# A change to a kernel

A Trainium2 kernel in raw Bass for eight cores. Each change is traced through the code before it is run; then its result is given, and at the end why.

## The inputs

From the reference program:

~~~python
kernel_name = 'mk_xattn_ffn_d2_seqx_r8_2c94a7'
~~~

The reference program's inputs, by name, type and shape, before any split over the cores:

~~~text
x: float32 [32, 128, 128]
ctx_1024: float32 [32, 128, 128]
L0_xattn_Wq: float32 [128, 128]
L0_xattn_bq: float32 [128]
L0_xattn_Wk: float32 [128, 128]
L0_xattn_bk: float32 [128]
L0_xattn_Wv: float32 [128, 128]
L0_xattn_bv: float32 [128]
L0_xattn_Wo: float32 [128, 128]
L0_xattn_bo: float32 [128]
L0_ffn_clip_x: float32 [1]
L0_ffn_clip_down: float32 [1]
L0_ffn_w_gate: float32 [352, 128]
L0_ffn_w_up: float32 [352, 128]
L0_ffn_w_down: float32 [128, 352]
L1_xattn_Wq: float32 [128, 128]
L1_xattn_Wk: float32 [128, 128]
L1_xattn_Wv: float32 [128, 128]
L1_xattn_bv: float32 [128]
L1_xattn_Wo: float32 [128, 128]
L1_xattn_bo: float32 [128]
L1_ffn_gate_w: float32 [16, 128]
L1_ffn_expert_bias: float32 [16]
L1_ffn_w1: float32 [16, 128, 128]
L1_ffn_w2: float32 [16, 128, 128]
L1_ffn_w3: float32 [16, 128, 128]
L1_ffn_sw1: float32 [128, 128]
L1_ffn_sw2: float32 [128, 128]
L1_ffn_sw3: float32 [128, 128]
~~~

## The kernel

This version passes the check below. Parts that the changes do not touch are left out, as marked.

~~~python
from contextlib import ExitStack, contextmanager
import concourse.bass as bass
from concourse import mybir
F32 = mybir.dt.float32
F16 = mybir.dt.float16
BF16 = mybir.dt.bfloat16
ALU = mybir.AluOpType
ACT = mybir.ActivationFunctionType
AX = mybir.AxisListType
P = 128
B = 32
S = 128
D = 128
H = 16
DK = D // H
HG = 4
NG = H // HG
CB = 4
CT = CB * S
NC = B // CB
CORES = 8
OWN = NC // CORES
OB = B // CORES
# ... lines 24 to 27 left out
E = 16
TOPK = 4
R = HG * DK
MROW = 3 * R
# ... lines 32 to 37 left out
EPS = 1e-5
# ... lines 39 to 41 left out
BIG = 1e30
LOSCALE = 2048.0
# ... lines 44 to 51 left out
def build(nc, x, ctxT, w, consts, outT):
    ds = bass.ds
    with ExitStack() as top:
        def sb(name, shape, dt=F32):
            return top.enter_context(nc.sbuf_tensor(name, shape, dt))
        def sem(name):
            return top.enter_context(nc.semaphore(name))
        X = sb("X", [P, B, D])
        XOWN = sb("XOWN", [P, OB, D])
        STATS = sb("STATS", [P, 2, B, 6])
        MV0, MV1 = sb("MV0", [P, B, 2]), sb("MV1", [P, B, 2])
        CMX = sb("CMX", [P, NC])
        MEAN = sb("MEAN", [P, OB])
        RSTD = sb("RSTD", [P, OB])
        VAR, NWS = sb("VAR", [P, OB]), sb("NWS", [P, OB])
        CONST = sb("CONST", [P, 3, CB])
        packed = sb("packed", [P, PACKED])
        identf = packed[:, 0:P]
# ... lines 70 to 78 left out
        onesf = sb("onesf", [P, P])
# ... lines 80 to 82 left out
        HL = sb("HL", [P, 2, 4, CT], F16)
# ... lines 84 to 89 left out
        HOWN = sb("HOWN", [P, NI, CT])
        EXPERTS = E + 1
        n_w = EXPERTS * D
        w_hi, w_lo = (sb(f"experts_{part}", [P, 3 * n_w], F16) for part in ("hi", "lo"))
        SEL = sb("SEL", [P, E, P], F16)
        GW = sb("GW", [P, E])
        EB = sb("EB", [P, E])
        sel_col = sb("sel_col", [P, E])
        PS = top.enter_context(nc.psum_tensor("PS", [P, 8 * 512], F32))
        bank = [PS[:, n * 512:(n + 1) * 512] for n in range(8)]
        def chunk_root(dve, moments, b, step):
            nc.vector.tensor_copy(MEAN[:, :], moments[:, b:b + CB, 0])
            nc.vector.tensor_scalar(VAR[:, :], moments[:, b:b + CB, 1], EPS, None, ALU.add).then_inc(step, 1)
            dve.wait_ge(step, 2)
            nc.vector.tensor_tensor(NWS[:, :], RSTD[:, :], RSTD[:, :], ALU.mult).then_inc(step, 1)
            dve.wait_ge(step, 3)
            nc.vector.scalar_tensor_tensor(NWS[:, :], NWS[:, :], -0.5, VAR[:, :], ALU.mult, ALU.mult).then_inc(step, 1)
# ... lines 107 to 112 stand in the diff
        q_hi, q_lo, k_hi, k_lo = range(4)
        RING_V = 3
        V_SLOT1 = NC % RING_V
        def k_stores(scratch, u):
            rows = scratch.rearrange("(m n d) t -> m d n t", n=3, d=DK)
            return [(rows[:, :, n, :], HL[:, u, part, :]) for n, part in ((0, k_hi), (2, k_hi), (1, k_lo))]
        def q_stores(scratch, u):
            rows = scratch.rearrange("(m n d) t -> m d n t", n=3, d=DK)
            return [(rows[:, :, n, :], HL[:, u, part, :]) for n, part in ((0, q_hi), (1, q_hi), (2, q_lo))]
        def k_loads(scratch, u):
            return [(KP[u][0:MROW, :, :], scratch.rearrange("(g r) t -> r g t", g=NG))]
        def q_loads(scratch, u):
            rows = scratch.rearrange("(g h r) t -> h r g t", g=NG, h=HG)
            step = MROW // HG
            return [(QD[u][step * h:step * (h + 1), :, h, :], rows[h]) for h in range(HG)]
        K_PIECE, V_PIECE, XT_PIECE, Q_PIECE = range(4)
# ... lines 129 to 135 stand in the diff
            nb = B if first else OB
            chunks = nb // CB
            TL = 3 if first else OB
            if first:
                PIECES = [(4 * c + p - (5 if c else 9), c, p) for c in range(chunks) for p in range(4)]
                PIECES += [(4 * chunks + p - 5, chunks, p) for p in (K_PIECE, V_PIECE)]
            else:
                PIECES = []
            order = {(c, p): n for n, (_, c, p) in enumerate(PIECES)}
# ... lines 145 to 154 left out
            LAST = nb + TL + 3
# ... lines 156 to 167 left out
            with ExitStack() as own:
                def osb(name, shape, dt=F32):
                    return own.enter_context(nc.sbuf_tensor(f"{name}{L}", shape, dt))
                XN = osb("XN", [P, 2, CB, D])
# ... lines 172 to 211 left out
                with nc.Block() as block:
# ... lines 213 to 290 left out
                    def _(pool):
                        count = [0]
                        def link(ins):
                            count[0] += 1
                            ins.then_inc(pstep, 1)
                            pool.wait_ge(pstep, count[0])
                        def normalise(which, moments, aggregated, c, out, done):
                            b = slice(c * CB, (c + 1) * CB)
                            full = [P, CB, D]
                            var, mean = moments[:, b, 1], moments[:, b, 0]
                            v, r = NWT[:, which, 0, :], NWT[:, which, 1, :]
                            pool.wait_ge(aggregated, (c + 1) * CB)
                            link(nc.gpsimd.tensor_tensor(v, var, CONST[:, 0, :], ALU.add))
                            link(nc.gpsimd.tensor_tensor(r, v, CONST[:, 1, :], ALU.pow))
                            link(nc.gpsimd.tensor_tensor(v, v, r, ALU.mult))
                            link(nc.gpsimd.tensor_tensor(v, v, r, ALU.mult))
                            link(nc.gpsimd.tensor_tensor(v, v, CONST[:, 1, :], ALU.mult))
                            link(nc.gpsimd.tensor_tensor(v, v, CONST[:, 2, :], ALU.add))
                            link(nc.gpsimd.tensor_tensor(r, r, v, ALU.mult))
                            link(nc.gpsimd.tensor_tensor(out, X[:, b, :], mean.unsqueeze(2).to_broadcast(full), ALU.subtract))
                            nc.gpsimd.tensor_tensor(out, out, r.unsqueeze(2).to_broadcast(full), ALU.mult).then_inc(done, 1)
# ... lines 312 to 325 left out
                        def split_weights(n):
                            a, b = (("w1", "sw1"), ("w3", "sw3"), ("w2", "sw2"))[n]
                            hi, lo = (part[:, n * n_w:(n + 1) * n_w] for part in (w_hi, w_lo))
# ... lines 329 to 332 left out
                        def load_weights(n):
# ... lines 334 to 336 left out
                            raw = w_raw[:, :].rearrange("p (e i) -> p e i", i=D)
                            pool.dma_start(raw[:, 0:E, :], w[a]).then_inc(w_in, 16)
                            pool.dma_start(raw[:, E, :], w[b]).then_inc(w_in, 16)
                        if first:
# ... lines 341 to 354 left out
                                    if s == 7 + 8 * n:
                                        split_weights(n)
                            own_power(pool, last_root)
# ... lines 358 to 363 stand in the diff
                            n = order[c, p]
                            u = q_slot(c)
                            out = piece_bank(c, p)
                            if not first or n >= 4 and (c, p) != (1, V_PIECE):
                                wait(pe, kept, n)
                                wait(pe, low, sum(order[cp] < n for cp in LOWS))
                            if first and (c, p) == (1, V_PIECE):
                                pe.wait_ge(kept, order[0, XT_PIECE] + 1)
# ... lines 372 to 375 left out
                            weights = 1 if not first or c == chunks else 0
# ... lines 377 to 387 left out
                        def scores(b, half):
                            c = b // CB
                            u, tok = q_slot(c), slice(b % CB * S, (b % CB + 1) * S)
                            at = max_bank(b, half)
# ... lines 392 to 486 left out
                        for s in range(START, LAST):
# ... lines 488 to 490 left out
                            if first and 0 <= s < TL:
                                warm(WARM_FILL)
                            if not first and alive(s):
                                warm(WARM_STEP)
                            if alive(t_):
# ... lines 496 to 501 stand in the diff
                                turn_maxima(s - 1)
                            if alive(o):
                                product_v(o)
# ... lines 505 to 514 left out
                            if first and s == LAST - 1:
                                pe.wait_ge(maxed, 2 * nb)
# ... lines 517 to 521 left out
                            if alive(t_):
                                scores_T(t_, 3)
                            if alive(o - 1):
# ... lines 525 to 530 stand in the diff
                            u = q_slot(c)
                            weights = 1 if not first or c == chunks else 0
                            act.wait_ge(piece_mm, order[c, p] + 1)
                            src = piece_bank(c, p)
                            if p == XT_PIECE:
                                ins = nc.scalar.copy(XNT[:, u, :], src)
                            if p in (K_PIECE, Q_PIECE):
                                part, bias = (k_hi, 1) if p == K_PIECE else (q_hi, 0)
                                if first and c >= 2:
                                    if p == K_PIECE:
                                        act.wait_ge(stored_k[u], 48 * (c // 2))
                                        act.wait_ge(spread, c - 1)
# ... lines 543 to 617 left out
                    def _(dve):
# ... lines 619 to 625 left out
                        def make_low(c, p):
                            weights = 1 if not first or c == chunks else 0
                            u = q_slot(c)
                            part, bias = (k_hi, 1) if p == K_PIECE else (q_hi, 0)
                            dve.wait_ge(kept, order[c, p] + 1)
                            nc.vector.scalar_tensor_tensor(HL[:, u, part + 1, :], piece_bank(c, p), bqk[:, weights, bias:bias + 1],
                                                           HL[:, u, part, :], ALU.add, ALU.subtract).then_inc(low, 1)
# ... lines 633 to 641 left out
                        def normalise(b):
                            dve.wait_ge(turned, b + 1)
                            wait(dve, of_turned, b - 1)
                            out = bank[6][:, 0:2 * S].rearrange("p (h v) -> p h v", v=HV)
                            nc.vector.reciprocal(REC[:, b % 2, :].unsqueeze(2), out[:, :, DK:DK + 1]).then_inc(recd, 1)
                            dve.wait_ge(recd, b + 1)
                            nc.vector.tensor_tensor(OQ[:, b % 2, :].rearrange("p (h d) -> p h d", d=DK), out[:, :, 0:DK],
                                                    REC[:, b % 2, :].unsqueeze(2).to_broadcast([P, H, DK]),
                                                    ALU.mult).then_inc(normed, 1)
# ... lines 651 to 690 left out
                        for s in range(START, LAST):
# ... lines 692 to 694 left out
                            if s == (START + OB if first else nb):
                                wait(dve, maxed, 0 if first else 2 * nb)
                                nc.vector.memset(bank[4][:, 0:2 * S], 0.0).then_inc(otz, 1)
# ... lines 698 to 709 left out
                            for b in stats_step.get(s, []):
                                moments_in(b)
                                if b == OB - 1:
                                    dve.wait_ge(agg0, OB)
# ... lines 714 to 719 stand in the diff
                            for c, p in at_step.get(s, []):
                                if (c, p) in low_order:
                                    make_low(c, p)
# ... lines 723 to 728 left out
                        if first:
# ... lines 730 to 735 left out
                            dve.wait_ge(agg1, nb)
# ... lines 737 to 761 left out
        ones_set, padded, made = sem("ones_set"), sem("short_tiles_padded"), sem("bias_operands_made")
# ... lines 763 to 777 left out
        def prepare_vector(dve):
            nc.vector.memset(CONST[:, 0, :], EPS)
            nc.vector.memset(CONST[:, 1, :], -0.5)
            nc.vector.memset(CONST[:, 2, :], 1.5)
            nc.vector.memset(onesf[:, :], 1.0).then_inc(const_made, 1)
            nc.vector.memset(WR[ROWS[-1]:P, NI - 1:2 * NI:NI, :], 0.0).then_inc(padded, 1)
        def prepare_biases(dve):
            dve.wait_ge(packed_in, 16 * len(packed_loads))
# ... lines 786 to 794 stand in the diff
                ins = nc.vector.tensor_scalar(BVW[:, L, :], identf, 0.0, bvc[:, L:L + 1], ALU.mult, ALU.add)
            ins.then_inc(made, 1)
        def prepare_pool(pool, root):
# ... lines 798 to 805 left out
            pool.wait_ge(root, 2)
            nc.gpsimd.memset(KP[1][MROW:MROW + 1, :, :], MSCALE).then_inc(rows_set[1], 1)
            pool.wait_ge(rows_set[1], 1)
        def ffn_weights_vector(dve):
            count = [0]
            def link(ins):
                count[0] += 1
                ins.then_inc(chain, 1)
# ... lines 814 to 835 left out
            def round_down():
                link(nc.vector.tensor_scalar(WDR[:, :], WDR[:, :], ISW[:, 2 * NI:], MAGIC, ALU.mult, ALU.add))
            def clip_tiles():
                linked()
                nc.vector.tensor_scalar(WR[:, :, :], WR[:, :, :], MAGIC, QMAX, ALU.subtract, ALU.min).then_inc(quantised, 1)
            def clip_down():
                nc.vector.tensor_scalar(WDR[:, :], WDR[:, :], MAGIC, QMAX, ALU.subtract, ALU.min).then_inc(quantised, 1)
# ... lines 843 to 856 stand in the diff
                link(nc.vector.tensor_scalar(SIG[:, :], SIG[:, :], 1.0, None, ALU.add))
            def sigmoid():
                linked()
                link(nc.vector.reciprocal(SIG[:, :], SIG[:, :]))
            return [largest, largest_down, scales, inverses, round_tiles(0), round_tiles(1), round_down, clip_tiles,
                    clip_down, diagonal, select_columns, select(0), select(1), sigmoid_sum, sigmoid]
        def ffn_weights_tensor(pe):
# ... lines 864 to 871 left out
            nc.tensor.matmul(bank[5][:, D:2 * D], onesf[:, :], sd_diag[:, :], start=True, stop=True).then_inc(w_turned, 1)
# ... lines 873 to 879 left out
        def ffn():
            LAST_TILE = NI - 1
            TURN, MUL = 1, 2
            RING = 4
            up_bank = bank[2:2 + RING]
            with ExitStack() as own:
                def osb(name, shape, dt=F32):
                    return own.enter_context(nc.sbuf_tensor(name, shape, dt))
# ... lines 888 to 901 left out
                turned, xq = sem("x_turned"), sem("x_integers")
                gate_mm, up_mm, silu = sem("gate_mm"), sem("up_mm"), sem("silu_done")
# ... lines 904 to 927 left out
                with nc.Block() as block:
# ... lines 929 to 931 left out
                        def link(ins):
                            count[0] += 1
                            ins.then_inc(step, 1)
                            dve.wait_ge(step, count[0])
# ... lines 936 to 1047 left out
                        def gate_up(*which):
                            def stage(n):
                                for i in which:
                                    m, rows = n * NI + i, ROWS[i]
                                    if i == 0:
                                        pe.wait_ge(xq, n + 1)
                                    if m >= 2:
                                        pe.wait_ge(silu, m - 1)
                                    nc.tensor.matmul(bank[m % 2][0:rows, :], WGT[:, 0, P * i:P * i + rows], XQ[:, n % 2, :],
                                                     start=True, stop=True).then_inc(gate_mm, 1)
                                    up_read(pe, m - RING)
                                    nc.tensor.matmul(up_bank[m % RING][0:rows, :], WGT[:, 1, P * i:P * i + rows],
                                                     XQ[:, n % 2, :], start=True, stop=True).then_inc(up_mm, 1)
                            return stage
# ... lines 1062 to 1077 left out
                    def _(act):
                        def round_input(n):
                            if n >= 2:
                                act.wait_ge(turned, n - 1)
                            xn = XOWN[:, :, :] if n < OWN else X[:, n * CB:(n + 1) * CB, :]
# ... lines 1083 to 1088 left out
                        def gate_silu(*which):
                            def stage(n):
                                for i in which:
                                    m, rows = n * NI + i, ROWS[i]
                                    act.wait_ge(gate_mm, m + 1)
# ... lines 1094 to 1096 left out
                                    if i == LAST_TILE:
                                        act.wait_ge(up_mm, m + 1)
                                        product_done(act, m - 2 * NI)
                                        nc.scalar.copy(UL[0:rows, n % 2, :], up_bank[m % RING][0:rows, :]).then_inc(up_kept, 1)
# ... lines 1101 to 1108 left out
                        nc.scalar.activation(HQ[:, 1, :], HOWN[:, 1, :], ACT.Copy, bias=-MAGIC).then_inc(h_ints, 1)
        W1, W3, W2 = ([part[:, n * n_w:(n + 1) * n_w].rearrange("p (e i) -> p e i", i=D) for part in (w_hi, w_lo)]
                      for n in range(3))
        def moe():
# ... lines 1113 to 1137 stand in the diff
                HH, HL = (osb(n, [P, SLOTS, TOK], F16) for n in ("HH", "HLE"))
                YT = osb("YT", [P, TOK])
                xn, turned, x_kept, x_hi, x_lo = (sem(f"m_{n}") for n in ("normed", "turned", "xt_kept", "x_hi", "x_lo"))
                logits, chain, ex = sem("m_logits"), sem("router_chain"), sem("router_exp")
# ... lines 1142 to 1217 stand in the diff
                            down_mm(j)
                    @block.scalar
                    def _(act):
                        def make_silu(j):
                            act.wait_ge(gate_mm, j + 1)
                            if j >= 2:
# ... lines 1224 to 1249 stand in the diff
                        act.wait_ge(yk, 1)
                        act.dma_start(outT, YT[:, :]).then_inc(stored, 16)
# ... lines 1252 to 1259 stand in the diff
                            make_low(nc.gpsimd, j).then_inc(hid_lo, 1)
                    @block.vector
                    def _(dve):
                        count = [0]
                        def link(ins):
                            count[0] += 1
                            ins.then_inc(chain, 1)
                            dve.wait_ge(chain, count[0])
                        def make_product(j):
                            dve.wait_ge(up_mm, j + 1)
                            dve.wait_ge(silu, j + 1)
                            if j >= RING:
                                dve.wait_ge(hid, j - RING + 1)
                            nc.vector.tensor_tensor(HU[:, j % RING, :], bank[2 + j % 2][:, :], SL[:, j % 2, :],
                                                    ALU.mult).then_inc(product, 1)
                        def gate(j):
# ... lines 1276 to 1301 stand in the diff
                        link(nc.vector.memset(T8[:, :, TOPK:], -BIG))
# ... lines 1303 to 1341 stand in the diff
        ffn()
        layer(1)
        moe()
def kernel(**inputs):
# ... lines 1346 to 1351 left out
    hidden = i[:, None] <= i[None, :]
    hidden[0, 0] = False
# ... lines 1354 to 1373 left out
    for core in range(CORES):
# ... lines 1375 to 1382 left out
    outT = nc.dram_tensor("outT", (D, OB * S), F32, kind="ExternalOutput").ap()
# ... lines 1384 to 1388 left out
~~~

## The check

Each version is built for the chip and then run in the instruction-level simulator with its race detector on. The run must end, and the outputs must be finite and agree with the reference within bounds. A version can fail by a data race, a semaphore race, a deadlock, NaN or inf, wrong values, a read of memory that it has not written, or a refusal by the build. The simulator fills memory that was never written with NaN and refuses most reads of bytes that still belong to an earlier tile.

## Change 1, to the kernel above

~~~diff
--- before.py
+++ after.py
@@ -107,6 +107,24 @@
             dve.wait_ge(step, 4)
             nc.vector.scalar_tensor_tensor(RSTD[:, :], NWS[:, :], 1.5, RSTD[:, :], ALU.add, ALU.mult).then_inc(step, 1)
             dve.wait_ge(step, 5)
+        def begin_root(moments, b, batches, step):
+            nc.vector.tensor_copy(MEAN[:, batches], moments[:, b + batches.start:b + batches.stop, 0])
+            nc.vector.tensor_scalar(VAR[:, batches], moments[:, b + batches.start:b + batches.stop, 1], EPS, None,
+                                    ALU.add).then_inc(step, 1)
+        def part_power(pool, batches, step):
+            pool.wait_ge(step, 1)
+            nc.gpsimd.tensor_tensor(RSTD[:, batches], VAR[:, batches], CONST[:, 1, batches], ALU.pow).then_inc(step, 1)
+        def finish_root(dve, batches, step):
+            r, v, n = RSTD[:, batches], VAR[:, batches], NWS[:, batches]
+            dve.wait_ge(step, 2)
+            nc.vector.tensor_tensor(n, r, r, ALU.mult).then_inc(step, 1)
+            dve.wait_ge(step, 3)
+            nc.vector.scalar_tensor_tensor(n, n, -0.5, v, ALU.mult, ALU.mult).then_inc(step, 1)
+            dve.wait_ge(step, 4)
+            nc.vector.scalar_tensor_tensor(r, n, 1.5, r, ALU.add, ALU.mult).then_inc(step, 1)
+            dve.wait_ge(step, 5)
+        EARLY, FINAL = slice(0, OB - 1), slice(OB - 1, OB)
+        early_root, final_root = sem("early_root_moe"), sem("final_root_moe")
         def own_power(pool, step):
             pool.wait_ge(step, 1)
             nc.gpsimd.tensor_tensor(RSTD[:, :], VAR[:, :], CONST[:, 1, :], ALU.pow).then_inc(step, 1)
@@ -129,7 +147,7 @@
         WEIGHTS_FROM = B - 1
         LEAD = 11
         WARM_START, WARM_FILL, WARM_FFN, WARM_DOWN, WARM_L1, WARM_MOE = 10, 3, 5, 7, 9, 5
-        WARM_AFTER_DOWN, WARM_STEP = 11, 1
+        WARM_AFTER_DOWN, WARM_STEP, WARM_TAIL, WARM_HEAD = 11, 1, 2, 2
         def layer(L):
             t = f"L{L}"
             first = L == 0
@@ -358,6 +376,7 @@
                         else:
                             own_power(pool, root)
                             add_bias(0)
+                            part_power(pool, EARLY, early_root)
                     @block.tensor
                     def _(pe):
                         def piece(c, p):
@@ -496,6 +515,8 @@
                                 scores_T(t_, 0)
                             if alive(o - 2):
                                 project_out(o - 2)
+                            if not first and o == nb:
+                                warm(WARM_TAIL, bank[5][:, 0:P])
                             if alive(t_):
                                 scores_T(t_, 1)
                             if alive(s - 1) and not late(s):
@@ -525,6 +546,8 @@
                                 turn_normed(o - 1)
                             if alive(o):
                                 turn_out(o)
+                            if not first and o >= nb - 1:
+                                warm(2 * WARM_TAIL if s == LAST - 1 else WARM_TAIL, bank[5][:, 0:P])
                     @block.scalar
                     def _(act):
                         def keep_piece(c, p):
@@ -714,6 +737,12 @@
                                     normalise_own()
                             if alive(o - 2):
                                 moments_out(o - 2)
+                            if not first and o - 2 == OB - 2:
+                                dve.wait_ge(agg1, OB - 1)
+                                begin_root(MV1, 0, EARLY, early_root)
+                            if not first and o - 2 == OB - 1:
+                                dve.wait_ge(agg1, OB)
+                                begin_root(MV1, 0, FINAL, final_root)
                             for c in range(chunks + 1 if first else 0):
                                 if s == (4 * c - 4 if c > 1 else (-8, TL)[c]):
                                     spread_k(c)
@@ -786,9 +815,9 @@
             for L in range(2):
                 ins = nc.vector.tensor_scalar(BVW[:, L, :], identf, 0.0, bvc[:, L:L + 1], ALU.mult, ALU.add)
             ins.then_inc(made, 1)
-        def warm(matmuls):
+        def warm(matmuls, at=bank[7][:, 3 * P:4 * P]):
             for _ in range(matmuls):
-                nc.tensor.matmul(bank[7][:, 3 * P:4 * P], onesf[:, :], onesf[:, :], start=True, stop=True)
+                nc.tensor.matmul(at, onesf[:, :], onesf[:, :], start=True, stop=True)
         def prepare_biases(dve):
             dve.wait_ge(packed_in, 16 * len(packed_loads))
             for L in range(2):
@@ -843,14 +872,14 @@
             def diagonal():
                 nc.vector.tensor_scalar(sd_diag[:, :], identf, SW[:, 2 * NI:], None, ALU.mult).then_inc(sd_made, 1)
             def select_columns():
-                link(nc.vector.scalar_tensor_tensor(sel_col[:, :], identf[:, E:2 * E], 1.0 / LOSCALE,
-                                                    identf[:, 0:E], ALU.mult, ALU.add))
+                link(nc.vector.tensor_tensor(sel_col[:, :], identf[:, E:2 * E], identf[:, 0:E], ALU.add))
             def select(part):
                 def stage():
                     if part == 0:
                         linked()
                     e = slice(part * E // 2, (part + 1) * E // 2)
-                    nc.vector.tensor_copy(SEL[:, e, :], sel_col[:, e].unsqueeze(2).to_broadcast([P, E // 2, P]))
+                    nc.vector.tensor_scalar(SEL[:, e, :], sel_col[:, e].unsqueeze(2).to_broadcast([P, E // 2, P]),
+                                            1.0 / LOSCALE, None, ALU.mult)
                 return stage
             def sigmoid_sum():
                 dve.wait_ge(expd, 1)
@@ -1113,25 +1142,32 @@
             TOK = OB * S
             EN = E + 1
             SHARED = E
-            order = [SHARED] + list(range(E))
-            AHEAD = 5
+            AHEAD, LEAD_END = 7, 4
             RING = AHEAD + 2
             SLOTS = 4
-            POOL_LOWS = EN - 2
+            SPREAD_ROWS = 2 * E
+            BY_DVE = (EN - 3, EN - 1)
+            by_pool = [j for j in range(EN) if j not in BY_DVE]
+            PARTS = [slice(0, (OB - 1) * S), slice((OB - 1) * S, TOK)]
+            PART_BATCHES = [range(OB - 1), range(OB - 1, OB)]
+            gate_ups_at, made = [], AHEAD
+            for j in range(EN):
+                upto = min(EN, j + 1 + max(LEAD_END, AHEAD - j // 2))
+                gate_ups_at.append(range(made, max(made, upto)))
+                made = max(made, upto)
             with ExitStack() as own:
                 def osb(name, shape, dt=F32):
                     return own.enter_context(nc.sbuf_tensor(name, shape, dt))
-                XN = osb("XNR", [P, OB, D])
+                XN = XOWN
                 XT = osb("XTR", [P, TOK])
                 XH, XL = osb("XHR", [P, TOK], F16), osb("XLR", [P, TOK], F16)
                 T8 = osb("T8", [P, OB, 8])
-                RAW, ABOVE, EQ, SC = (osb(n, [P, OB, E]) for n in ("RAW", "ABOVE", "EQ", "SC"))
+                SC, SI, EX, EQ = (osb(n, [P, OB, E]) for n in ("SC", "SI", "EX", "EQ"))
                 BI, CUT = osb("BI", [P, OB, E + TOPK]), osb("CUT", [P, OB, E + TOPK])
                 CNT = osb("CNT", [P, OB])
-                GH = osb("GH", [P, OB, E], F16)
-                GP = osb("GP", [P, OB, 2 * E])
+                GG = osb("GG", [P, OB, 2 * E], F16)
                 GT = osb("GT", [P, TOK], F16)
-                SG, SD = osb("SG", [P, OB, E]), osb("SD", [P, OB, E])
+                identh = osb("identh", [P, P], F16)
                 SL = osb("SLE", [P, 2, TOK])
                 HU = osb("HU", [P, RING, TOK])
                 HE = osb("HE", [P, SLOTS, TOK])
@@ -1142,76 +1178,97 @@
                 gates, g_turned, g_kept = sem("gates"), sem("gates_turned"), sem("gates_kept")
                 gate_mm, up_mm, spread, down = sem("e_gate_mm"), sem("e_up_mm"), sem("gates_spread"), sem("e_down_mm")
                 silu, product, hid = sem("e_silu"), sem("e_product"), sem("e_hidden")
-                hid_hi, hid_lo, hid_lo_last = sem("e_hidden_hi"), sem("e_hidden_lo"), sem("e_hidden_lo_last")
+                hid_hi, hid_lo, hid_lo_dve = sem("e_hidden_hi"), sem("e_hidden_lo"), sem("e_hidden_lo_dve")
                 yk, stored = sem("y_kept"), sem("out_stored")
-                root = sem("own_root_moe")
+                ident_made, padded_gates = sem("half_identity"), sem("gates_padded")
                 full = [P, OB, E]
                 ybank, gbanks, rbank = bank[4], (bank[5], bank[6]), bank[7]
+                idle = bank[3][:, 0:P]
+                xbanks = (bank[7], bank[6])
                 def low_made(eng, j):
-                    if j < POOL_LOWS:
-                        eng.wait_ge(hid_lo, j + 1)
+                    if j in BY_DVE:
+                        eng.wait_ge(hid_lo_dve, BY_DVE.index(j) + 1)
                     else:
-                        eng.wait_ge(hid_lo_last, j + 1 - POOL_LOWS)
+                        eng.wait_ge(hid_lo, by_pool.index(j) + 1)
+                def hidden(j):
+                    return HU[:, j % RING, :] if j == SHARED else HE[:, j % SLOTS, :]
                 def make_low(engine, j):
-                    return engine.tensor_tensor(HL[:, j % SLOTS, :], HE[:, j % SLOTS, :], HH[:, j % SLOTS, :], ALU.subtract)
+                    return engine.tensor_tensor(HL[:, j % SLOTS, :], hidden(j), HH[:, j % SLOTS, :], ALU.subtract)
                 with nc.Block() as block:
                     @block.tensor
                     def _(pe):
+                        def matmul(out, weights, moving, first, last):
+                            return nc.tensor.matmul(out, weights, moving, start=first, stop=last, skip_group_check=True)
                         def split_product(out, weights, e, hi, lo, first, last):
-                            nc.tensor.matmul(out, weights[0][:, e, :], hi, start=first, stop=False, skip_group_check=True)
-                            nc.tensor.matmul(out, weights[0][:, e, :], lo, start=False, stop=False, skip_group_check=True)
-                            return nc.tensor.matmul(out, weights[1][:, e, :], hi, start=False, stop=last,
-                                                    skip_group_check=True)
+                            matmul(out, weights[0][:, e, :], hi, first, False)
+                            matmul(out, weights[0][:, e, :], lo, False, False)
+                            return matmul(out, weights[1][:, e, :], hi, False, last)
                         def gate_up(j):
-                            k, e = j % 2, order[j]
+                            k = j % 2
                             if j >= 2:
                                 pe.wait_ge(silu, j - 1)
-                            split_product(bank[k][:, :], W1, e, XH[:, :], XL[:, :], True, True).then_inc(gate_mm, 1)
+                            split_product(bank[k][:, :], W1, j, XH[:, :], XL[:, :], True, True).then_inc(gate_mm, 1)
                             if j >= 2:
                                 pe.wait_ge(product, j - 1)
-                            split_product(bank[2 + k][:, :], W3, e, XH[:, :], XL[:, :], True, True).then_inc(up_mm, 1)
+                            split_product(bank[2 + k][:, :], W3, j, XH[:, :], XL[:, :], True, True).then_inc(up_mm, 1)
+                        def first_highs():
+                            pe.wait_ge(x_hi, 2)
+                            for k, weights in ((0, W1), (2, W3)):
+                                for part in range(2):
+                                    matmul(bank[k][:, :], weights[part][:, 0, :], XH[:, :], part == 0, False)
+                        def first_lows():
+                            pe.wait_ge(x_lo, 2)
+                            matmul(bank[0][:, :], W1[0][:, 0, :], XL[:, :], False, True).then_inc(gate_mm, 1)
+                            matmul(bank[2][:, :], W3[0][:, 0, :], XL[:, :], False, True).then_inc(up_mm, 1)
+                        def turn_x(part):
+                            for b in PART_BATCHES[part]:
+                                pe.wait_ge(xn, b + 1)
+                                ins = nc.tensor.transpose(xbanks[part][:, b * S:(b + 1) * S], XN[:, b, :], identf)
+                            ins.then_inc(turned, 1)
+                        def route(part):
+                            pe.wait_ge(x_kept, part + 1)
+                            for b in PART_BATCHES[part]:
+                                ins = nc.tensor.matmul(gbanks[0][:, b * E:(b + 1) * E], XT[:, b * S:(b + 1) * S], GW[:, :],
+                                                       start=True, stop=True)
+                            ins.then_inc(logits, 1)
                         def spread_gates(j):
-                            e = order[j]
-                            if e == SHARED:
-                                return
-                            if j == 1:
+                            if j == 0:
                                 pe.wait_ge(g_kept, 1)
-                            if j >= 3:
+                                if SPREAD_ROWS > 2 * E:
+                                    pe.wait_ge(padded_gates, 1)
+                            if j >= 2:
                                 pe.wait_ge(hid, j - 1)
-                            nc.tensor.matmul(gbanks[j % 2][:, :], SEL[:, e, :], GT[:, :],
+                            nc.tensor.matmul(gbanks[j % 2][:, :], SEL[0:SPREAD_ROWS, j, :], GT[0:SPREAD_ROWS, :],
                                              start=True, stop=True).then_inc(spread, 1)
                         def down_mm(j):
                             k = j % SLOTS
                             low_made(pe, j)
-                            ins = split_product(ybank[:, :], W2, order[j], HH[:, k, :], HL[:, k, :], False, j == EN - 1)
-                            ins.then_inc(down, 1)
+                            split_product(ybank[:, :], W2, j, HH[:, k, :], HL[:, k, :], False, j == EN - 1).then_inc(down, 1)
                         for b in range(OB):
                             nc.tensor.matmul(ybank[:, b * S:(b + 1) * S], X[:, b, :], identf, start=b == 0,
                                              stop=False, skip_group_check=True)
-                        for b in range(OB):
-                            pe.wait_ge(xn, b + 1)
-                            ins = nc.tensor.transpose(rbank[:, b * S:(b + 1) * S], XN[:, b, :], identf)
-                        ins.then_inc(turned, 1)
-                        pe.wait_ge(x_lo, 1)
-                        gate_up(0)
-                        pe.wait_ge(x_kept, 1)
-                        for b in range(OB):
-                            ins = nc.tensor.matmul(gbanks[0][:, b * E:(b + 1) * E], XT[:, b * S:(b + 1) * S], GW[:, :],
-                                                   start=True, stop=True)
-                        ins.then_inc(logits, 1)
+                        warm(WARM_HEAD, idle)
+                        turn_x(0)
+                        warm(WARM_HEAD, idle)
+                        turn_x(1)
+                        warm(WARM_HEAD, idle)
+                        route(0)
+                        first_highs()
+                        route(1)
+                        first_lows()
                         for j in range(1, AHEAD):
                             gate_up(j)
                         pe.wait_ge(gates, 1)
+                        pe.wait_ge(ident_made, 1)
                         for b in range(OB):
-                            ins = nc.tensor.transpose(rbank[0:2 * E, b * S:(b + 1) * S], GP[:, b, :], identf)
+                            ins = nc.tensor.matmul(rbank[0:2 * E, b * S:(b + 1) * S], GG[:, b, :], identh[:, :],
+                                                   start=True, stop=True)
                         ins.then_inc(g_turned, 1)
                         for j in range(EN):
-                            if j + AHEAD < EN:
-                                gate_up(j + AHEAD)
-                            if j < EN - 1:
+                            for n in gate_ups_at[j]:
+                                gate_up(n)
+                            if j != SHARED:
                                 spread_gates(j)
-                            if j == EN - 2:
-                                spread_gates(EN - 1)
                             if j >= 2:
                                 down_mm(j - 2)
                         for j in (EN - 2, EN - 1):
@@ -1224,26 +1281,31 @@
                                 act.wait_ge(product, j - 1)
                             nc.scalar.activation(SL[:, j % 2, :], bank[j % 2][:, :], ACT.Silu).then_inc(silu, 1)
                         def make_hi(j):
-                            act.wait_ge(hid, j + 1)
+                            if j == SHARED:
+                                act.wait_ge(product, j + 1)
+                            else:
+                                act.wait_ge(hid, j + 1)
                             if j >= SLOTS:
                                 act.wait_ge(down, j - SLOTS + 1)
-                            nc.scalar.copy(HH[:, j % SLOTS, :], HE[:, j % SLOTS, :]).then_inc(hid_hi, 1)
+                            nc.scalar.copy(HH[:, j % SLOTS, :], hidden(j)).then_inc(hid_hi, 1)
                         nc.scalar.activation(YT[:, 0:1], onesf[:, 0:1], ACT.Silu)
-                        act.wait_ge(turned, 1)
-                        nc.scalar.copy(XH[:, :], rbank[:, :]).then_inc(x_hi, 1)
-                        act.wait_ge(x_lo, 1)
-                        nc.scalar.copy(XT[:, :], rbank[:, :]).then_inc(x_kept, 1)
-                        for j in range(3):
+                        for n, part in enumerate(PARTS):
+                            act.wait_ge(turned, n + 1)
+                            nc.scalar.copy(XH[:, part], xbanks[n][:, part]).then_inc(x_hi, 1)
+                        for n, part in enumerate(PARTS):
+                            act.wait_ge(x_lo, n + 1)
+                            nc.scalar.copy(XT[:, part], xbanks[n][:, part]).then_inc(x_kept, 1)
+                        for j in range(2):
                             make_silu(j)
                         act.wait_ge(ex, 1)
-                        nc.scalar.activation(EQ[:, :, :], SC[:, :, :], ACT.Silu).then_inc(ex, 1)
-                        for j in range(3, AHEAD):
+                        nc.scalar.activation(SI[:, :, :], SC[:, :, :], ACT.Silu).then_inc(ex, 1)
+                        for j in range(2, AHEAD):
                             make_silu(j)
                         act.wait_ge(g_turned, 1)
                         nc.scalar.copy(GT[0:2 * E, :], rbank[0:2 * E, :]).then_inc(g_kept, 1)
                         for j in range(EN):
-                            if j + AHEAD < EN:
-                                make_silu(j + AHEAD)
+                            for n in gate_ups_at[j]:
+                                make_silu(n)
                             make_hi(j)
                         act.wait_ge(down, EN)
                         nc.scalar.copy(YT[:, :], ybank[:, :]).then_inc(yk, 1)
@@ -1252,8 +1314,12 @@
                         act.wait_ge(stored, 16)
                     @block.gpsimd
                     def _(pool):
-                        own_power(pool, root)
-                        for j in range(POOL_LOWS):
+                        part_power(pool, FINAL, final_root)
+                        nc.gpsimd.tensor_copy(identh[:, :], identf).then_inc(ident_made, 1)
+                        if SPREAD_ROWS > 2 * E:
+                            pool.wait_ge(ident_made, 1)
+                            nc.gpsimd.memset(GT[2 * E:, :], 0.0).then_inc(padded_gates, 1)
+                        for j in by_pool:
                             pool.wait_ge(hid_hi, j + 1)
                             if j >= SLOTS:
                                 pool.wait_ge(down, j - SLOTS + 1)
@@ -1276,26 +1342,31 @@
                             dve.wait_ge(product, j + 1)
                             if j >= SLOTS:
                                 low_made(dve, j - SLOTS)
-                            if order[j] == SHARED:
-                                ins = nc.vector.tensor_copy(HE[:, j % SLOTS, :], HU[:, j % RING, :])
-                            else:
-                                dve.wait_ge(spread, j)
-                                ins = nc.vector.tensor_tensor(HE[:, j % SLOTS, :], HU[:, j % RING, :],
-                                                              gbanks[j % 2][:, :], ALU.mult)
-                            ins.then_inc(hid, 1)
-                        nc.vector.memset(GT[:, :], 0.0)
+                            dve.wait_ge(spread, j + 1)
+                            nc.vector.tensor_tensor(HE[:, j % SLOTS, :], HU[:, j % RING, :], gbanks[j % 2][:, :],
+                                                    ALU.mult).then_inc(hid, 1)
+                        def low_here(j):
+                            dve.wait_ge(hid_hi, j + 1)
+                            dve.wait_ge(down, j - SLOTS + 1)
+                            make_low(nc.vector, j).then_inc(hid_lo_dve, 1)
+                        def normalise(batches):
+                            for b in batches:
+                                nc.vector.tensor_scalar(XN[:, b, :], X[:, b, :], MEAN[:, b:b + 1], RSTD[:, b:b + 1],
+                                                        ALU.subtract, ALU.mult).then_inc(xn, 1)
+                        def x_low(n):
+                            dve.wait_ge(x_hi, n + 1)
+                            nc.vector.tensor_tensor(XL[:, PARTS[n]], xbanks[n][:, PARTS[n]], XH[:, PARTS[n]],
+                                                    ALU.subtract).then_inc(x_lo, 1)
                         nc.vector.memset(BI[:, :, E:], -BIG)
-                        chunk_root(dve, MV1, 0, root)
-                        for b in range(OB):
-                            nc.vector.tensor_scalar(XN[:, b, :], X[:, b, :], MEAN[:, b:b + 1], RSTD[:, b:b + 1],
-                                                    ALU.subtract, ALU.mult).then_inc(xn, 1)
-                        dve.wait_ge(x_hi, 1)
-                        nc.vector.tensor_tensor(XL[:, :], rbank[:, :], XH[:, :], ALU.subtract).then_inc(x_lo, 1)
-                        make_product(0)
-                        dve.wait_ge(logits, 1)
-                        nc.vector.tensor_copy(RAW[:, :, :], gbanks[0][:, 0:OB * E])
-                        link(nc.vector.tensor_tensor(BI[:, :, 0:E], gbanks[0][:, 0:OB * E].rearrange("p (b e) -> p b e", b=OB),
-                                                     EB[:, :].unsqueeze(1).to_broadcast(full), ALU.add))
+                        finish_root(dve, EARLY, early_root)
+                        normalise(PART_BATCHES[0])
+                        finish_root(dve, FINAL, final_root)
+                        normalise(PART_BATCHES[1])
+                        x_low(0)
+                        x_low(1)
+                        dve.wait_ge(logits, 2)
+                        raw = gbanks[0][:, 0:OB * E].rearrange("p (b e) -> p b e", b=OB)
+                        link(nc.vector.tensor_tensor(BI[:, :, 0:E], raw, EB[:, :].unsqueeze(1).to_broadcast(full), ALU.add))
                         for b in range(OB):
                             ins = nc.vector.max(T8[:, b, :], BI[:, b, 0:E])
                         link(ins)
@@ -1303,39 +1374,31 @@
                         for b in range(OB):
                             ins = nc.vector.match_replace(CUT[:, b, :], T8[:, b, :], BI[:, b, :], BIG)
                         link(ins)
-                        link(nc.vector.tensor_tensor(ABOVE[:, :, :], CUT[:, :, 0:E], BI[:, :, 0:E], ALU.is_equal))
-                        link(nc.vector.scalar_tensor_tensor(SC[:, :, :], ABOVE[:, :, :], -BIG, RAW[:, :, :],
-                                                            ALU.mult, ALU.add))
+                        make_product(0)
+                        link(nc.vector.scalar_tensor_tensor(SC[:, :, :], CUT[:, :, 0:E], -BIG, raw, ALU.add, ALU.add))
                         link(nc.vector.tensor_reduce(CNT[:, :], SC[:, :, :], AX.X, ALU.max))
                         nc.vector.scalar_tensor_tensor(SC[:, :, :], SC[:, :, :], -1.0, CNT[:, :].unsqueeze(2).to_broadcast(full),
                                                        ALU.add, ALU.subtract).then_inc(ex, 1)
                         make_product(1)
-                        dve.wait_ge(ex, 1)
-                        link(nc.vector.reciprocal(SG[:, :, :], SC[:, :, :]))
+                        dve.wait_ge(ex, 2)
+                        link(nc.vector.tensor_tensor(EX[:, :, :], SC[:, :, :], SI[:, :, :], ALU.subtract))
+                        link(nc.vector.reciprocal(EX[:, :, :], EX[:, :, :]))
+                        link(nc.vector.tensor_tensor(EX[:, :, :], SI[:, :, :], EX[:, :, :], ALU.mult))
+                        link(nc.vector.tensor_reduce(CNT[:, :], EX[:, :, :], AX.X, ALU.add))
+                        link(nc.vector.reciprocal(CNT[:, :], CNT[:, :]))
                         make_product(2)
-                        dve.wait_ge(ex, 2)
-                        link(nc.vector.tensor_tensor(SG[:, :, :], EQ[:, :, :], SG[:, :, :], ALU.mult))
-                        link(nc.vector.tensor_scalar(SD[:, :, :], SG[:, :, :], -1.0, 1.0, ALU.mult, ALU.add))
-                        link(nc.vector.reciprocal(SD[:, :, :], SD[:, :, :]))
-                        link(nc.vector.tensor_tensor(EQ[:, :, :], SG[:, :, :], SD[:, :, :], ALU.mult))
-                        link(nc.vector.tensor_reduce(CNT[:, :], EQ[:, :, :], AX.X, ALU.add))
-                        link(nc.vector.reciprocal(CNT[:, :], CNT[:, :]))
-                        link(nc.vector.tensor_tensor(EQ[:, :, :], EQ[:, :, :], CNT[:, :].unsqueeze(2).to_broadcast(full),
-                                                     ALU.mult))
-                        link(nc.vector.tensor_copy(GH[:, :, :], EQ[:, :, :]))
-                        nc.vector.tensor_copy(GP[:, :, 0:E], GH[:, :, :])
-                        link(nc.vector.tensor_tensor(GP[:, :, E:], EQ[:, :, :], GH[:, :, :], ALU.subtract))
-                        nc.vector.tensor_scalar(GP[:, :, E:], GP[:, :, E:], LOSCALE, None, ALU.mult).then_inc(gates, 1)
+                        link(nc.vector.scalar_tensor_tensor(EQ[:, :, :], EX[:, :, :], LOSCALE,
+                                                            CNT[:, :].unsqueeze(2).to_broadcast(full), ALU.mult, ALU.mult))
+                        link(nc.vector.tensor_copy(GG[:, :, 0:E], EQ[:, :, :]))
+                        nc.vector.tensor_tensor(GG[:, :, E:], EQ[:, :, :], GG[:, :, 0:E], ALU.subtract).then_inc(gates, 1)
                         for j in range(3, AHEAD):
                             make_product(j)
-                        for j in range(EN):
+                        for j in range(EN - 1):
                             gate(j)
-                            if j + AHEAD < EN:
-                                make_product(j + AHEAD)
-                        for j in range(POOL_LOWS, EN):
-                            dve.wait_ge(hid_hi, j + 1)
-                            dve.wait_ge(down, j - SLOTS + 1)
-                            make_low(nc.vector, j).then_inc(hid_lo_last, 1)
+                            for n in gate_ups_at[j]:
+                                make_product(n)
+                        for j in BY_DVE:
+                            low_here(j)
         k_scratch, q_scratch = ([nc.dram_tensor(f"{n}_scratch{u}", [3 * D, CT], F16, kind="Internal").ap()
                                  for u in range(2)] for n in "kq")
         layer(0)
~~~

### Trace

1. Hunks in order.
- `begin_root`, `part_power`, `finish_root`: slices of MEAN, VAR, RSTD and NWS, with build-level semaphores `early_root`, `final_root`.
- `WARM_TAIL`, `WARM_HEAD`: constants.
- Layer-1 Pool: `part_power(pool, EARLY, early_root)`.
- Layer-1 PE: two warm calls on `bank[5][:, 0:P]`.
- Layer-1 Vector: `begin_root` for batches 0-2, then batch 3, behind `agg1`.
- `warm` gains a target argument.
- `select_columns`, `select`: 1/LOSCALE moves onto all of SEL.
- moe setup: expert order natural with the shared one last (j=16), AHEAD 7, RING 9, `gate_ups_at`, XN is XOWN, GG/identh in fp16, `BY_DVE` = (14, 16).
- moe PE: two x banks, split routing, first product in two parts, gate transpose as an fp16 matmul.
- moe Scalar, Pool, Vector: matching streams.

2. The split root. Layer-1 Vector runs `begin_root(MV1, 0, EARLY, early_root)`, value 1. Pool waits 1, writes RSTD[:, 0:3], value 2. In moe `finish_root` waits 2, then 3, 4, 5, each raised by the Vector instruction before. `final_root` does the same, with its Pool power in moe. Could RSTD[:, 0:3] be overwritten while layer 1 still reads it? Layer 1's `normalise_own()` runs on Vector before `begin_root`, and Pool starts only on `begin_root`'s increment. MEAN has no increment of its own, but it precedes the VAR write on the same FIFO, and its reader comes after the Pool round trip. Slices are [P,3] and [P,1], and CONST is sliced alike; Pool sees SBUF only.

3. Trip numbers: layer 1 has nb=4, TL=4, LAST=11. If o is s-TL-1, o-2=2 falls at s=9 and o-2=3 at s=10, both inside the loop. The definition of o, and how `moments_out` raises `agg1`, are left out.

4. The tail warm writes on bank 5. The first stands at o=4, the others from o=3 after `turn_out(o)`. Is another engine still in bank 5? Printed users are bank 6 for the turned output and bank 4, zeroed once `maxed` reaches 2*nb. What layer 1 keeps in bank 5 stands in left-out lines. By o=3 `product_v(3)` has been issued, so the score work is at its end. The Trainium skill calls two engines in one bank and quadrant a collision, so this place stays a residual risk, with no printed conflict.

5. moe names. `made` becomes a local integer in `moe`; the semaphore `made` is used by `prepare_biases` in the outer scope and is unaffected. `order` and `POOL_LOWS` have no remaining printed use in moe. `warm`'s default evaluates `bank[7]` at definition, after `bank` exists. XOWN is rewritten in a later block than its readers in layer 0 and ffn. HU grows 4 KiB and XNR gives back 2 KiB; the total cannot be formed.

6. x preparation. `turn_x(0)` fills bank 7 columns 0-383, `turn_x(1)` bank 6 columns 384-511. Scalar copies XH part 0 (bank 7), then part 1 (bank 6). Vector `x_low(0)` waits `x_hi` 1 and reads bank 7 while Scalar may be in bank 6. Can Scalar and Vector meet? Scalar's XT part 0 waits `x_lo` 1, when Vector has left bank 7; `x_low(1)` waits `x_hi` 2, when Scalar has left bank 6; XT part 1 waits `x_lo` 2. The two stay in different banks. PE meanwhile is in 3, 5, 0 or 2.

7. First product and routing. `route(0)` waits `x_kept` 1; `first_highs` opens banks 0 and 2, each with one start; `route(1)` waits `x_kept` 2; `first_lows` adds and stops. Route's starts clear only bank 5 bits, and each logit column is written once. Logits reach 2, which Vector waits for before reading `raw`. Bank 3 warm products are overwritten by `gate_up(1)` on the same engine.

8. Gate arithmetic. `match_replace` puts BIG at the four chosen places and uses the four pads for the -BIG entries. SC = (CUT - BIG) + raw gives exactly raw when chosen and about -1e30 otherwise. After subtracting 1 and the maximum, x ≤ -1. SI = x·s, so EX = SI/(SC-SI) = s/(1-s) = e^x. Is a rejected expert NaN? SI there is zero, the difference -1e30, its reciprocal -1e-30, the product zero. Finite. `ex` goes 1 (Vector), 2 (Scalar); Vector waits 2 before reading SI.

9. Scaling. EQ is 2048·gate, at most 2048, inside fp16. GG holds high and low; `GG.T @ identh` gives [32, 128], both operands fp16, and the copy to GT is exact for fp16 values. SEL has 2^-11 on rows e and 16+e, normal in fp16, so the spread is (hi+lo)/2048. SEL and GT are read on rows 0-31 only, all of GT's being written by the Scalar copy. identh is covered by `ident_made`.

10. Bank reuse after routing. `rbank` (bank 7) is rewritten after `gates`, later than both x reads. `spread_gates(0)` writes bank 5 after `g_kept`, hence after the linked SC read of `raw`. `spread_gates(1)` writes bank 6 after `x_kept` 2. Spread j≥2 waits `hid` j-1, so `gate(j-2)` has read its bank.

11. `gate_ups_at`: j=0 gives 7; 1 gives 8; 2 none; 3 gives 9; 4 none; 5 gives 10; 6 none; 7 to 12 give 11 to 16; then none. All 17 appear once, in the same order on PE, Scalar and Vector. Every index falls before j=16, so Vector's `range(EN - 1)` loop misses none.

12. Deadlock before the loop: PE's `gate_up(6)` needs `silu` 5 and `product` 5. Scalar does silu 0, 1, waits `ex` 1 (given before `make_product(1)`), then 2-6. Vector's products 3 and 4 follow `gates`, which needs nothing further from PE. It runs through.
 In the loop: PE j=3, `gate_up(9)`, needs product 8, made after `gate(0)`. PE j=12, `gate_up(16)`, needs product 15, made after `gate(10)`, whose spread is earlier. Down(j-2) needs hi(j-2), whose silus are for gate_ups already issued.

13. The end. `gate(15)` needs low 11 and spread 16; the latter precedes `down_mm(13)` on PE. Vector's low 14 waits `hid_hi` 15 and `down` 11; Pool's low 15 is its fifteenth, matching `by_pool.index(15)+1` = 15. hi(16) waits product 17 and down 13; low 16 is the second of `hid_lo_dve`. No cycle.

14. Slots. HU slot 16%9=7 was expert 7's; product 16 waits `hid` 8. HE slot reuse waits the old low, which itself follows the old hi. HH and HL wait `down` j-3. For j=16 `hidden` reads HU, never rewritten. Each holds.

15. Weighing: no fault is found in the printed lines. The riskiest visible access is bank 6, shared by x part 1 and the odd spreads, closed by `pe.wait_ge(x_kept, part + 1)`. The unseen risks are the tail warm products in bank 5 and `agg1`'s counting. The forecast is a pass.

Verdict before the run: it passes the check (chance of passing: 83 in 100).

### Result

The version passed the check. It also gave the right result on a Trainium2 chip.

## Why change 1 passed

A near version failed with a data race:

~~~text
PsumBankConflict: PSUM bank conflict (core 0): Activation READ(PS) and the earlier PE WRITE(PS) both use PSUM bank 4, partitions 0-31, and nothing orders them: the earlier instruction is PE instruction #1547 and engine Activation is only synchronized with PE instructions through #1544.
Prior Instruction I-5271 :  PE Matmult out=[dt.float32@PS_set+2304:[[4096, 128], [1, 256]]] in=[dt.float16@HH_set+256:[[2048, 128], [1, 256]], dt.float16@experts_lo_set+6400:[[6528, 128], [1, 128]]] start_tensor_calc=False stop_tensor_calc=True tile_size=(128, 128) tile_position=(0, 0)  update:S[e_down_mm]++1
[cut]
~~~

From that version to this one (the hunks that bear on the fault; 2 others are left out):

~~~diff
--- before.py
+++ after.py
@@ -1151,5 +1151,4 @@
             PARTS = [slice(0, (OB - 1) * S), slice((OB - 1) * S, TOK)]
             PART_BATCHES = [range(OB - 1), range(OB - 1, OB)]
-            YHALF = [slice(0, TOK // 2), slice(TOK // 2, TOK)]
             gate_ups_at, made = [], AHEAD
             for j in range(EN):
@@ -1245,10 +1244,5 @@
                             k = j % SLOTS
                             low_made(pe, j)
-                            if j < EN - 1:
-                                split_product(ybank[:, :], W2, j, HH[:, k, :], HL[:, k, :], False, False).then_inc(down, 1)
-                            else:
-                                for half in YHALF:
-                                    split_product(ybank[:, half], W2, j, HH[:, k, half], HL[:, k, half], False,
-                                                  True).then_inc(down, 1)
+                            split_product(ybank[:, :], W2, j, HH[:, k, :], HL[:, k, :], False, j == EN - 1).then_inc(down, 1)
                         for b in range(OB):
                             nc.tensor.matmul(ybank[:, b * S:(b + 1) * S], X[:, b, :], identf, start=b == 0,
@@ -1315,13 +1309,8 @@
                             make_hi(j)
                         act.wait_ge(down, EN)
-                        nc.scalar.copy(YT[:, YHALF[0]], ybank[:, YHALF[0]]).then_inc(yk, 1)
+                        nc.scalar.copy(YT[:, :], ybank[:, :]).then_inc(yk, 1)
                         act.wait_ge(yk, 1)
-                        act.dma_start(outT[:, YHALF[0]], YT[:, YHALF[0]]).then_inc(stored, 16)
-                        act.wait_ge(stored, 32)
-                    @block.sync
-                    def _(sp):
-                        sp.wait_ge(yk_dve, 1)
-                        sp.dma_start(outT[:, YHALF[1]], YT[:, YHALF[1]]).then_inc(stored, 16)
-                        sp.wait_ge(stored, 32)
+                        act.dma_start(outT, YT[:, :]).then_inc(stored, 16)
+                        act.wait_ge(stored, 16)
                     @block.gpsimd
                     def _(pool):
~~~

The place where this could most easily have broken is the final read of the output accumulator, `ybank` = `bank[4]`. All 17 experts (EN = E + 1) add into it, and Scalar copies it out while PE is the engine that wrote it last.

What keeps it right is that `down_mm` raises `down` once per expert, on the last matmul of one whole-bank `split_product(ybank[:, :], ...)`. After `act.wait_ge(down, EN)` the count is 17, so no PE write to bank 4 remains when `nc.scalar.copy(YT[:, :], ybank[:, :])` starts.

The near version split expert 16 over `YHALF`, each half raising `down`, for a total of 18. Count 17 then meant only that columns 0-255 were done. Scalar could then read them while PE was still writing the other half. The message shows this: the write starts at PS+2304, which is 2048 + 256, spans 256 columns, and updates `e_down_mm`. Scalar is ordered only through #1544, and the write is #1547. That #1544 ends the first half is likely, since a half takes three matmuls.

Disjoint columns do not help. The message names bank 4, and the Trainium skill's PSUM page says two engines in one bank and 32-partition quadrant collide whatever the columns, with an error and wrong data. The near version on a chip: not run.

The trace in hindsight. The forecast was right. No step traced the final bank 4 read: step 13, "The end", stops at `hid_lo_dve` and leaves out `act.wait_ge(down, EN)`. Step 15 ranked bank 6 first.

Step 6, "PE meanwhile is in 3, 5, 0 or 2", is false. During the XH part 0 copy PE may be in bank 6 through `turn_x(1)`; that copy reads bank 7, so nothing breaks.

Step 12, "`gates`, which needs nothing further from PE", holds only in the sense that PE has already issued what is needed, and the step does not say so. `make_product(2)` stands before `gates` and waits `up_mm` 3, which `gate_up(2)` supplies earlier.

Steps 3 and 4 rested on left-out lines (`o`, `agg1`, bank 5 users). The simulator pass and the chip result show no failure there, without printing the ordering.

To carry over. When the last accumulation into a PSUM bank is split or its increments are recounted, check that the reader's wait covers the last PE write to that bank, not just to the columns it reads.
